# A change to a kernel

A Trainium2 kernel in Tile for eight cores. Each change is traced through the code before it is run; then its result is given, and at the end why.

## The inputs

From the reference program:

~~~python
kernel_name = 'mk_xattn_ffn_d1_seqx_r4_a789c2'
~~~

The reference program's inputs, by name, type and shape, before any split over the cores:

~~~text
x: bfloat16 [4, 512, 256]
ctx_1024: bfloat16 [4, 512, 256]
L0_xattn_Wq: bfloat16 [256, 256]
L0_xattn_bq: bfloat16 [256]
L0_xattn_Wo: bfloat16 [256, 256]
L0_xattn_bo: bfloat16 [256]
L0_ffn_gate_w: bfloat16 [8, 256]
L0_ffn_gate_b: bfloat16 [8]
L0_ffn_w1: bfloat16 [8, 256, 352]
L0_ffn_b1: bfloat16 [8, 352]
L0_ffn_w3: bfloat16 [8, 256, 352]
L0_ffn_b3: bfloat16 [8, 352]
L0_ffn_w2: bfloat16 [8, 352, 256]
L0_ffn_b2: bfloat16 [8, 256]
L0_ffn_sw1: bfloat16 [256, 352]
L0_ffn_sb1: bfloat16 [352]
L0_ffn_sw3: bfloat16 [256, 352]
L0_ffn_sb3: bfloat16 [352]
L0_ffn_sw2: bfloat16 [352, 256]
L0_ffn_sb2: bfloat16 [256]
~~~

## The kernel

This version passes the check below.

~~~python
from concourse import mybir
import concourse.bass as bass
from concourse.masks import make_identity
BF = mybir.dt.bfloat16
F32 = mybir.dt.float32
U32 = mybir.dt.uint32
I32 = mybir.dt.int32
AF = mybir.ActivationFunctionType
OP = mybir.AluOpType
AX = mybir.AxisListType
ENG = mybir.EngineType
EPS = 1e-5
NCH = 25
WARM = 5
GROUPS = [list(range(8))]
QLIM, KSCALE = 160.0, 0.4375
def input_shard_spec():
    return {
        "x": (("core_a", "core_b"), "hbm", None),
        "ctx_1024": (("core_a", "core_b"), None, None),
    }
def nosync(tc, a, b, why):
    tc.add_manual_dep(
        a.ins, b.ins.name,
        mybir.DependencyInfo(mybir.DependencyClass.NoSync, mybir.DependencyReason.DATA),
        reason=why,
    )
def kernel(tc, ins, outs):
    nc = tc.nc
    x, ctx = ins["x"], ins["ctx_1024"]
    Wq, bq, Wo, bo = (ins["L0_xattn_" + n] for n in ("Wq", "bq", "Wo", "bo"))
    P = {n: ins["L0_ffn_" + n] for n in ("gate_w", "gate_b", "w1", "b1", "w3", "b3", "w2", "b2", "sw1", "sb1", "sw3", "sb3", "sw2", "sb2")}
    out = outs[0]
    with (
        tc.sbuf_pool(name="cst", bufs=1) as cst,
        tc.sbuf_pool(name="wrk", bufs=2) as wrk,
        tc.psum_pool(name="ps", bufs=1) as ps,
    ):
        def T(shape, dt, name, pool=cst, **k):
            return pool.tile(shape, dt, name=name, **k)
        def SC(dt=F32):
            return scores.tile([128, 1024 if dt == F32 else 2048], dt, name="sc", tag="sc", bufs=2)
        def LB():
            return hidden.tile([128, 512], F32, name="lb", tag="lb", bufs=4)
        def FB(dt=F32):
            return ps.tile([128, 512 if dt == F32 else 1024], dt, name="fb", tag="fb", bufs=2)
        def MB(dt=F32):
            return ps.tile([128, 512 if dt == F32 else 1024], dt, name="mb", tag="mb", bufs=1)
        def OB(dt=F32):
            return ps.tile([128, 512 if dt == F32 else 1024], dt, name="ob", tag="ob", bufs=1)
        xs = T([128, 2, 256], BF, "xs")
        cx = T([128, 4, 256], BF, "cx")
        wq = T([128, 2, 256], BF, "wq")
        wo = T([128, 2, 256], BF, "wo")
        rq = T([2, 128], BF, "rq")
        rows = T([64, 128], BF, "rows")
        bob = T([128, 256], BF, "bob")
        gbb = T([128, 8], BF, "gbb")
        gw = T([8, 256], BF, "gw")
        b2a = T([128, 256], BF, "b2a")
        nc.scalar.dma_start(out=xs[:], in_=x[0].rearrange("(j p) d -> p j d", p=128))
        nc.sync.dma_start(out=cx[:], in_=ctx[0].rearrange("(j p) d -> p j d", p=128))
        nc.sync.dma_start(out=wq[:], in_=Wq[:, :].rearrange("(k p) d -> p k d", p=128))
        nc.sync.dma_start(out=rq[:], in_=bq[:].rearrange("(k p) -> k p", p=128))
        nc.scalar.preload_act_table_set("natural_log_exp_and_others")
        ident = T([128, 128], BF, "ident")
        make_identity(nc, ident[:])
        zero = T([128, 512], BF, "zero")
        nc.vector.memset(zero[:], 0.0)
        epst = T([128, 1], F32, "epst")
        nc.vector.memset(epst[:], EPS)
        mask = T([128, 8, 128], BF, "mask")
        nc.vector.memset(mask[:], 1.0)
        for hs in (0, 4):
            m = mask[:, hs:hs + 4, :]
            nc.gpsimd.affine_select(out=m, in_=m, compare_op=OP.is_ge, fill=0.0, base=-16 * hs,
                                    pattern=[[-16, 4], [0, 128]], channel_multiplier=1)
            nc.gpsimd.affine_select(out=m, in_=m, compare_op=OP.is_ge, fill=0.0, base=16 * hs + 15,
                                    pattern=[[16, 4], [0, 128]], channel_multiplier=-1)
        vaug = T([128, 4, 16, 17], BF, "vaug")
        nc.vector.memset(vaug[:, :, :, 16:17], 1.0)
        nc.vector.memset(rows[:], 0.0)
        nc.vector.memset(b2a[:], 0.0)
        ones = T([128, 128], BF, "ones")
        nc.vector.memset(ones[:], 1.0)
        ones16 = T([16, 128], BF, "ones16")
        nc.gpsimd.memset(ones16[:], 1.0)
        own = T([68, 4], BF, "own")
        nc.gpsimd.memset(own[:], 1.0)
        nc.gpsimd.affine_select(out=own[:], in_=own[:], compare_op=OP.is_ge, fill=0.0, base=0, pattern=[[-17, 4]], channel_multiplier=1)
        nc.gpsimd.affine_select(out=own[:], in_=own[:], compare_op=OP.is_ge, fill=0.0, base=16, pattern=[[17, 4]], channel_multiplier=-1)
        iota8 = T([128, 8], F32, "iota8")
        nc.gpsimd.iota(iota8[:], pattern=[[1, 8]], base=0, channel_multiplier=0, allow_small_or_imprecise_dtypes=True)
        w1 = T([128, 2, 3168], BF, "w1")
        w3 = T([128, 2, 3168], BF, "w3")
        w2 = T([128, NCH, 256], BF, "w2")
        nc.sync.dma_start(out=wo[:], in_=Wo[:, :].rearrange("(k p) d -> p k d", p=128))
        nc.sync.dma_start(out=bob[:], in_=bo[:].partition_broadcast(128))
        nc.sync.dma_start(out=gw[:], in_=P["gate_w"][:, :])
        for w, src in ((w1, "sw1"), (w3, "sw3")):
            nc.sync.dma_start(out=w[:, :, 2816:3168], in_=P[src][:, :].rearrange("(k p) h -> p k h", p=128))
        nc.sync.dma_start(out=rows[2:24, :], in_=P["b1"][:, :].flatten().rearrange("(c p) -> c p", p=128))
        nc.sync.dma_start(out=rows[24:26, :], in_=P["sb1"][0:256].rearrange("(c p) -> c p", p=128))
        nc.sync.dma_start(out=rows[26:27, 0:96], in_=P["sb1"][256:352].rearrange("(c p) -> c p", p=96))
        nc.sync.dma_start(out=rows[27:49, :], in_=P["b3"][:, :].flatten().rearrange("(c p) -> c p", p=128))
        nc.sync.dma_start(out=rows[49:51, :], in_=P["sb3"][0:256].rearrange("(c p) -> c p", p=128))
        nc.sync.dma_start(out=rows[51:52, 0:96], in_=P["sb3"][256:352].rearrange("(c p) -> c p", p=96))
        nc.sync.dma_start(out=gbb[:], in_=P["gate_b"][:].partition_broadcast(128))
        for e0 in (0, 2, 4, 6):
            for w, src in ((w1, "w1"), (w3, "w3")):
                for k in range(2):
                    nc.sync.dma_start(
                        out=w[:, k, e0 * 352:(e0 + 2) * 352].rearrange("p (e h) -> p e h", e=2),
                        in_=P[src][e0:e0 + 2, k * 128:(k + 1) * 128, :].rearrange("e p h -> p e h"),
                    )
        nc.sync.dma_start(out=w2[:, 22:24, :], in_=P["sw2"][0:256, :].rearrange("(c p) d -> p c d", p=128))
        nc.sync.dma_start(out=w2[0:96, 24, :], in_=P["sw2"][256:352, :])
        nc.sync.dma_start(out=b2a[0:8, :], in_=P["b2"][:, :])
        nc.sync.dma_start(out=b2a[8:9, :], in_=P["sb2"][:].unsqueeze(0))
        w2f = P["w2"][:, :, :].rearrange("e h d -> (e h) d")
        for a, b in ((0, 11), (11, 22)):
            nc.sync.dma_start(out=w2[:, a:b, :], in_=w2f[a * 128:b * 128, :].rearrange("(c p) d -> p c d", p=128))
        st = T([128, 2, 6], F32, "st")
        mv = T([128, 2, 2], F32, "mv")
        rstd = T([128, 2], F32, "rstd")
        xn = T([128, 2, 256], BF, "xn")
        xnT = [T([128, 2, 128], BF, f"xnT{j}") for j in range(2)]
        QT = [[T([128, 128], BF, f"QT{j}{c}") for c in range(2)] for j in range(2)]
        KT = [T([128, 512], BF, f"KT{c}") for c in range(2)]
        bqb = T([128, 2], BF, "bqb")
        bq32 = T([128, 2], F32, "bq32")
        Qb = [[[T([128, 4, 128], BF, f"Qb{j}{c}{h}") for h in range(2)] for c in range(2)] for j in range(2)]
        ctT = [T([128, 512], BF, f"ctT{k}") for k in range(2)]
        sqK = [T([128, 512], BF, f"sqK{c}") for c in range(2)]
        sqQ = [[T([128, 128], BF, f"sqQ{j}{c}") for c in range(2)] for j in range(2)]
        indK = T([128, 8], BF, "indK")
        gm = T([128, 1], F32, "gm")
        gf = T([128, 1], BF, "gf")
        gi = T([128, 1], I32, "gi")
        cB = T([128, 256], F32, "cB")
        xr = T([128, 2, 256], F32, "xr")
        U = [T([128, NCH, 128], BF, f"U{j}") for j in range(2)]
        H = [T([128, NCH, 128], BF, f"H{j}") for j in range(2)]
        rwp = [T([128, 128], BF, f"rwp{j}") for j in range(2)]
        x2 = [T([128, 256], F32, f"x2{j}") for j in range(2)]
        x2T = [T([128, 2, 128], BF, f"x2T{j}") for j in range(2)]
        rw = [T([128, 8], F32, f"rw{j}") for j in range(2)]
        rwT = [T([128, 128], BF, f"rwT{j}") for j in range(2)]
        biasT = T([128, 64], F32, "biasT")
        gwT = T([128, 2, 8], BF, "gwT")
        for j in range(2):
            nc.gpsimd.memset(U[j][:, 24, :], 0.0)
            nc.gpsimd.memset(rwp[j][:], 0.0)
            nc.gpsimd.memset(rwp[j][:, 8:9], 1.0)
        def xstats(j):
            nc.vector.bn_stats(st[:, j, :], xs[:, j, :])
        def xaggr(j):
            nc.vector.bn_aggr(mv[:, j, :], st[:, j, :])
        def xrstd(j):
            nc.scalar.activation(rstd[:, j:j + 1], mv[:, j, 1:2], AF.Ln, bias=epst[:])
            nc.scalar.activation(rstd[:, j:j + 1], rstd[:, j:j + 1], AF.Exp, scale=-0.5)
        def xnorm(j):
            nc.vector.tensor_scalar(xn[:, j, :], xs[:, j, :], mv[:, j, 0:1], rstd[:, j:j + 1], OP.subtract, OP.mult)
        def xtrans(j, bank=MB):
            p = bank(BF)
            for k in range(2):
                nc.tensor.transpose(p[:, k * 128:(k + 1) * 128], xn[:, j, k * 128:(k + 1) * 128], ident[:])
            nc.vector.tensor_copy(xnT[j][:].rearrange("p k t -> p (k t)"), p[:, 0:256])
        def qproj(j, c, pool):
            q = pool()
            for k in range(2):
                nc.tensor.matmul(q[:, 0:128], wq[:, k, c * 128:(c + 1) * 128], xnT[j][:, k, :], start=k == 0, stop=k == 1)
            nc.vector.tensor_scalar(QT[j][c][:], q[:, 0:128], bq32[:, c:c + 1], None, OP.add)
        def qmask(j, c, h, eng):
            eng.tensor_tensor(Qb[j][c][h][:], QT[j][c][:].unsqueeze(1).to_broadcast([128, 4, 128]),
                              mask[:, 4 * h:4 * h + 4, :], OP.mult)
        def kproj(c):
            kp = FB()
            for k in range(2):
                nc.tensor.matmul(kp[:], wq[:, k, c * 128:(c + 1) * 128], ctT[k][:], start=k == 0, stop=k == 1)
            return kp
        def vproj(t2, eng):
            vp = FB()
            for t in (2 * t2, 2 * t2 + 1):
                for k in range(2):
                    nc.tensor.matmul(vp[:, (t % 2) * 256:(t % 2) * 256 + 256], ctT[k][:, t * 128:(t + 1) * 128], wq[:, k, :], start=k == 0, stop=k == 1)
            (eng.copy if eng is nc.scalar else eng.tensor_copy)(
                vaug[:, 2 * t2:2 * t2 + 2, :, 0:16], vp[:].rearrange("p (t h d) -> p t h d", t=2, d=16))
        def gwt(bank):
            rps = bank(BF)
            for k in range(2):
                nc.tensor.transpose(rps[:, 8 * k:8 + 8 * k], gw[:, k * 128:(k + 1) * 128], ident[0:8, 0:8])
            nc.vector.tensor_copy(gwT[:], rps[:, 0:16].rearrange("p (k e) -> p k e", k=2))
        def biast(bank):
            rps = bank(BF)
            nc.tensor.transpose(rps[:, 0:64], rows[:], ident[0:64, 0:64])
            nc.vector.tensor_copy(biasT[:], rps[:, 0:64])
        def residual(bank):
            cbp = bank()
            for c in range(2):
                nc.tensor.matmul(cbp[:, 0:256], bqb[:, c:c + 1].to_broadcast([128, 128]), wo[:, c, :], start=c == 0, stop=c == 1)
            nc.vector.tensor_tensor(cB[:], cbp[:, 0:256], bob[:], OP.add)
            for j in range(2):
                nc.gpsimd.tensor_tensor(xr[:, j, :], xs[:, j, :], cB[:], OP.add)
        def guard_squares():
            for c in range(2):
                nc.vector.tensor_tensor(sqK[c][:], KT[c][:], KT[c][:], OP.mult)
                for j in range(2):
                    nc.vector.tensor_tensor(sqQ[j][c][:], QT[j][c][:], QT[j][c][:], OP.mult)
        def guard_flag(bank):
            gp = bank()
            for c in range(2):
                for t in range(4):
                    i = c * 4 + t
                    nc.tensor.matmul(gp[:, i * 8:(i + 1) * 8], sqK[c][:, t * 128:(t + 1) * 128], indK[:], start=True, stop=True)
                for j in range(2):
                    i = 8 + c * 2 + j
                    nc.tensor.matmul(gp[:, i * 8:(i + 1) * 8], sqQ[j][c][:], mask[:, :, 0], start=True, stop=True)
            nc.vector.tensor_reduce(gm[:], gp[:, 0:96], AX.X, OP.max)
            nc.vector.tensor_scalar(gf[:], gm[:], QLIM, None, OP.is_gt)
        def guard_sum(bank):
            gp = bank()
            nc.tensor.matmul(gp[:, 0:1], ones[:], gf[:], start=True, stop=True)
            nc.vector.tensor_copy(gi[:], gp[:, 0:1])
        att = {}
        def S(k):
            j, s, p2 = k // 8, (k % 8) // 2, k % 2
            c, h = s // 2, s % 2
            sc = SC()
            for i in range(2):
                t = 2 * p2 + i
                nc.tensor.matmul(sc[:, i * 512:(i + 1) * 512], KT[c][:, t * 128:(t + 1) * 128],
                                 Qb[j][c][h][:].rearrange("p h q -> p (h q)"), start=True, stop=True)
            att[k] = sc
        def E(k):
            j, s, p2 = k // 8, (k % 8) // 2, k % 2
            if p2 == 0:
                att["pt", j, s] = T([128, 4, 512], BF, "pt", wrk)
            pt = att["pt", j, s]
            nc.scalar.activation(pt[:, 2 * p2:2 * p2 + 2, :], att.pop(k)[:].rearrange("p (t n) -> p t n", t=2), AF.Exp, scale=0.25)
        def PV(k):
            j, s = k // 8, (k % 8) // 2
            if s == 0:
                att["o", j] = OB()
            ov = att["o", j][:, 0:272].rearrange("p (h d) -> p h d", d=17)
            pt = att.pop(("pt", j, s))
            for h in range(4):
                for t in range(4):
                    nc.tensor.matmul(ov[:, 4 * s + h, :], pt[:, t, h * 128:(h + 1) * 128], vaug[:, t, 4 * s + h, :],
                                     start=t == 0, stop=t == 3)
        def normalise(at, o):
            ov = o[:, 0:272].rearrange("p (h d) -> p h d", d=17)
            rs = T([128, 16], F32, "rs", wrk)
            nc.vector.reciprocal(rs[:], ov[:, :, 16])
            nc.vector.tensor_tensor(at[:].rearrange("p (h d) -> p h d", d=16), ov[:, :, 0:16],
                                    rs[:].unsqueeze(2).to_broadcast([128, 16, 16]), OP.mult)
        def finish_attention(j):
            at = att["at", j] = T([128, 256], BF, "at", wrk)
            normalise(at, att["o", j])
            with tc.If(unsafe > 0, preferred_fallthrough_block=False):
                mx = T([128, 16], F32, "mx", wrk)
                mb = T([128, 16], BF, "mb", wrk)
                mT = T([16, 128], BF, "mT", wrk)
                mm = T([16, 16, 128], BF, "mm", wrk)
                for h in range(16):
                    s = FB()
                    nc.tensor.matmul(s[:], Qb[j][h // 8][h // 4 % 2][:, h % 4, :], KT[h // 8][:], start=True, stop=True)
                    nc.vector.tensor_reduce(mx[:, h:h + 1], s[:], AX.X, OP.max)
                nc.vector.tensor_scalar(mb[:], mx[:], -1.0, None, OP.mult)
                tp = MB(BF)
                nc.tensor.transpose(tp[0:16, 0:128], mb[:], ident[:])
                nc.vector.tensor_copy(mT[:], tp[0:16, 0:128])
                nc.vector.tensor_tensor(mm[:], mT[:].unsqueeze(1).to_broadcast([16, 16, 128]),
                                        ident[0:16, 0:16].unsqueeze(2).to_broadcast([16, 16, 128]), OP.mult)
                o = OB()
                for s in range(4):
                    pm = T([128, 4, 512], BF, "pm", wrk, bufs=1)
                    wm = T([68, 4, 128], BF, "wm", wrk, bufs=1)
                    for t in range(4):
                        sc = FB()
                        nc.tensor.matmul(sc[:], KT[s // 2][:, t * 128:(t + 1) * 128],
                                         Qb[j][s // 2][s % 2][:].rearrange("p h q -> p (h q)"), start=True, stop=False)
                        nc.tensor.matmul(sc[:], ones16[:], mm[:, 4 * s:4 * s + 4, :].rearrange("p h q -> p (h q)"),
                                         start=False, stop=True)
                        nc.scalar.activation(pm[:, t, :], sc[:], AF.Exp, scale=0.25)
                    w = MB()
                    for t in range(4):
                        nc.tensor.matmul(w[0:68, :], vaug[:, t, 4 * s:4 * s + 4, :].rearrange("p h d -> p (h d)"), pm[:, t, :],
                                         start=t == 0, stop=t == 3)
                    nc.vector.tensor_tensor(wm[:], w[0:68, :].rearrange("p (h q) -> p h q", h=4),
                                            own[:].unsqueeze(2).to_broadcast([68, 4, 128]), OP.mult)
                    for h in range(4):
                        nc.tensor.matmul(o[:, 68 * s:68 * s + 68], wm[:, h, :], ident[0:68, 0:68], start=h == 0, stop=h == 3)
                normalise(at, o)
        def mid(j):
            def turn(dst, src):
                tp = MB(BF)
                for k in range(2):
                    nc.tensor.transpose(tp[:, k * 128:(k + 1) * 128], src[:, k * 128:(k + 1) * 128], ident[:])
                nc.vector.tensor_copy(dst[:].rearrange("p k t -> p (k t)"), tp[:, 0:256])
            at = att["at", j]
            aT = T([128, 2, 128], BF, "aT", wrk)
            turn(aT, at)
            yield "aT"
            op = MB()
            for k in range(2):
                nc.tensor.matmul(op[:, 0:256], aT[:, k, :], wo[:, k, :], start=k == 0, stop=k == 1)
            nc.vector.tensor_tensor(x2[j][:], op[:, 0:256], xr[:, j, :], OP.add)
            s2 = T([128, 6], F32, "s2", wrk)
            m2 = T([128, 2], F32, "m2", wrk)
            r2 = T([128, 1], F32, "r2", wrk)
            nc.vector.bn_stats(s2[:], x2[j][:])
            nc.vector.bn_aggr(m2[:], s2[:])
            yield "x2"
            nc.scalar.activation(r2[:], m2[:, 1:2], AF.Ln, bias=epst[:])
            att["exp"] = nc.scalar.activation(r2[:], r2[:], AF.Exp, scale=-0.5)
            yield "r2"
            x2n = T([128, 256], BF, "x2n", wrk)
            nc.vector.tensor_scalar(x2n[:], x2[j][:], m2[:, 0:1], r2[:], OP.subtract, OP.mult)
            xf = T([128, 256], F32, "xf", wrk)
            xl = T([128, 256], BF, "xl", wrk)
            xlT = T([128, 2, 128], BF, "xlT", wrk)
            nc.gpsimd.tensor_scalar(xf[:], x2[j][:], m2[:, 0:1], r2[:], OP.subtract, OP.mult)
            nc.gpsimd.tensor_tensor(xl[:], xf[:], x2n[:], OP.subtract)
            yield "x2n"
            turn(x2T[j], x2n)
            yield "x2T"
            turn(xlT, xl)
            yield "xlT"
            lg = MB()
            for n, (v, k) in enumerate([(v, k) for v in (x2T[j], xlT) for k in range(2)]):
                nc.tensor.matmul(lg[:, 0:8], v[:, k, :], gwT[:, k, :], start=n == 0, stop=n == 3)
            nm = T([128, 1], F32, "nm", wrk)
            ex = T([128, 8], F32, "ex", wrk)
            se = T([128, 1], F32, "se", wrk)
            sm = T([128, 8], F32, "sm", wrk)
            bi = T([128, 8], F32, "bi", wrk)
            t8 = T([128, 8], F32, "t8", wrk)
            i8 = T([128, 8], U32, "i8", wrk)
            f2 = T([128, 2], F32, "f2", wrk)
            r0 = T([128, 8], F32, "r0", wrk)
            nc.vector.tensor_reduce(nm[:], lg[:, 0:8], AX.X, OP.max, negate=True)
            yield "logits"
            if j == 0:
                nc.scalar.activation(ex[:], lg[:, 0:8], AF.Exp, bias=nm[:], accum_out=se[:])
                yield "ex"
            else:
                th = T([128, 8], F32, "th", wrk)
                nh = T([128, 1], F32, "nh", wrk)
                nc.vector.tensor_scalar(nh[:], nm[:], 0.5, None, OP.mult)
                a = nc.scalar.activation(th[:], lg[:, 0:8], AF.Tanh, bias=nh[:], scale=0.5)
                nosync(tc, a, att["exp"], "tanh table after the exps")
                yield "ex"
                nc.vector.tensor_scalar(ex[:], th[:], -1.0, 1.0, OP.mult, OP.add)
                yield
                nc.vector.reciprocal(ex[:], ex[:])
                yield
                nc.vector.scalar_tensor_tensor(ex[:], th[:], 1.0, ex[:], OP.add, OP.mult)
                yield
                nc.vector.tensor_reduce(se[:], ex[:], AX.X, OP.add)
                yield
            nc.vector.reciprocal(se[:], se[:])
            yield
            nc.vector.tensor_scalar(sm[:], ex[:], se[:], None, OP.mult)
            yield
            nc.vector.tensor_tensor(bi[:], sm[:], gbb[:], OP.add)
            yield
            nc.vector.max(t8[:], bi[:])
            yield
            nc.vector.max_index(i8[:], t8[:], bi[:])
            yield
            nc.vector.tensor_copy(f2[:], i8[:, 0:2])
            yield
            nc.vector.scalar_tensor_tensor(r0[:], iota8[:], f2[:, 0:1], sm[:], OP.is_equal, OP.mult)
            nc.vector.scalar_tensor_tensor(rw[j][:], iota8[:], f2[:, 1:2], sm[:], OP.is_equal, OP.mult)
            yield
            nc.vector.tensor_tensor(rw[j][:], rw[j][:], r0[:], OP.add)
            yield
            nc.vector.tensor_copy(rwp[j][:, 0:8], rw[j][:])
            yield
            tp = MB(BF)
            nc.tensor.transpose(tp[:, 0:128], rwp[j][:], ident[:])
            nc.vector.tensor_copy(rwT[j][:], tp[:, 0:128])
            att["rw"] = 1
            yield "rw"
        tails = []
        class Unit:
            def __init__(self, j, cs):
                self.j, self.cs = j, [(i, c, 96 if c == 24 else 128) for i, c in enumerate(cs)]
            def mm(self, bank, fold=False):
                self.b, self.a, self.fold = bank(), bank(), fold
                n, c0 = len(self.cs), self.cs[0][1]
                for wt, f in ((w3, self.b), (w1, self.a)):
                    pre = fold and wt is w1
                    if pre:
                        nc.tensor.matmul(f[:, 0:n * 128], rows[:], ident[0:64, 2 + c0:2 + c0 + n].unsqueeze(2).to_broadcast([64, n, 128]),
                                         start=True, stop=False)
                    for i, c, m in self.cs:
                        for k in range(2):
                            nc.tensor.matmul(f[0:m, i * 128:(i + 1) * 128], wt[:, k, c * 128:c * 128 + m],
                                             x2T[self.j][:, k, :], start=k == 0 and not pre,
                                             stop=k == 1 and (not pre or i == n - 1))
            def bias(self, eng):
                n = len(self.cs)
                self.tb = T([128, 4, 128], BF, "tb", wrk, bufs=6)
                for i, c, m in self.cs:
                    b, b3c = self.b[0:m, i * 128:(i + 1) * 128], biasT[0:m, 27 + c:28 + c]
                    if eng == "act":
                        nc.scalar.activation(self.tb[0:m, i, :], b, AF.Identity, bias=b3c)
                    else:
                        nc.vector.tensor_scalar(self.tb[0:m, i, :], b, b3c, None, OP.add)
            def prod(self):
                n, c0 = len(self.cs), self.cs[0][1]
                if self.fold:
                    nc.vector.tensor_tensor(U[self.j][:, c0:c0 + n, :], self.a[:, 0:n * 128].rearrange("p (c t) -> p c t", t=128),
                                            self.tb[:, 0:n, :], OP.mult)
                    return
                for i, c, m in self.cs:
                    nc.vector.scalar_tensor_tensor(U[self.j][0:m, c, :], self.a[0:m, i * 128:(i + 1) * 128], biasT[0:m, 2 + c:3 + c],
                                                   self.tb[0:m, i, :], OP.add, OP.mult)
        def silu(j, c0, c1):
            a = nc.scalar.activation(H[j][:, c0:c1, :], U[j][:, c0:c1, :], AF.Silu)
            nosync(tc, a, att["exp"], "silu table after the exps")
        cuts = {352 * e // 128: (352 * e % 128, i) for i, e in enumerate((1, 2, 3, 5, 6, 7))}
        w2lo = T([128, 6, 256], BF, "w2lo")
        w2hi = T([128, 6, 256], BF, "w2hi")
        def split_w2():
            for c, (r, i) in cuts.items():
                nc.gpsimd.affine_select(out=w2lo[:, i, :], in_=w2[:, c, :], compare_op=OP.is_ge, fill=0.0,
                                        base=r - 1, pattern=[[0, 256]], channel_multiplier=-1)
                nc.gpsimd.affine_select(out=w2hi[:, i, :], in_=w2[:, c, :], compare_op=OP.is_ge, fill=0.0,
                                        base=-r, pattern=[[0, 256]], channel_multiplier=1)
        fin = [T([128, 256], BF, f"fin{j}") for j in range(2)]
        def layer2(j, banks):
            z = MB()
            for c in (22, 23, 24):
                m = 96 if c == 24 else 128
                nc.tensor.matmul(z[:, 0:256], H[j][0:m, c, :], w2[0:m, c, :], start=c == 22, stop=False)
            nc.tensor.matmul(z[:, 0:256], rwT[j][:], b2a[:], start=False, stop=True)
            acc = T([128, 256], F32, "acc", wrk)
            nc.vector.tensor_tensor(acc[:], z[:, 0:256], x2[j][:], OP.add)
            yield
            for e in range(8):
                oe = banks[e % len(banks)]()
                lo, hi = 352 * e, 352 * (e + 1)
                parts = []
                for c in range(lo // 128, (hi + 127) // 128):
                    w = w2[:, c, :]
                    if c in cuts:
                        w = (w2hi if c * 128 < lo else w2lo)[:, cuts[c][1], :]
                    parts.append((c, w))
                oo = oe[:, 0:256]
                for n, (c, w) in enumerate(parts):
                    nc.tensor.matmul(oo, H[j][:, c, :], w, start=n == 0, stop=n == len(parts) - 1)
                nc.vector.scalar_tensor_tensor(fin[j][:] if e == 7 else acc[:], oo, rw[j][:, e:e + 1], acc[:], OP.mult, OP.add)
                yield
        every = [T([128, 8, 256], BF, f"every{j}") for j in range(2)]
        def send(j, fin):
            with tc.collective(replica_groups=GROUPS, shared_outs=[every[j][:]], sems=1) as cc:
                (recv,) = cc.sems
                cc.remote_dma_broadcast_einops(every[j][:], fin[:], remote_sem=recv, repeat="R p f -> S p R f")
                cc.wait_inc(recv, 16, acquire=[every[j][:]])
            nc.sync.dma_start(out=out[:].flatten_outer_dims().rearrange("(r j p) d -> p j r d", j=2, p=128)[:, j], in_=every[j][:])
        def run(g, n=1000):
            for _ in range(n):
                if next(g, "end") == "end":
                    return
        def until(g, mark):
            for m in g:
                if m == mark:
                    return
        ordered = tc.manual_schedule(engines={ENG.PE, ENG.Activation, ENG.DVE})
        ordered.__enter__()
        scores_pool = tc.psum_pool(name="scores", bufs=1)
        scores = scores_pool.__enter__()
        junk = SC()
        for i in range(WARM):
            nc.tensor.matmul(junk[:, 0:512], zero[:, 0:128], zero[:], start=True, stop=True)
        xstats(0)
        xaggr(0)
        ctp = [OB(BF), FB(BF)]
        for k in range(2):
            for t in range(4):
                nc.tensor.transpose(ctp[k][:, t * 128:(t + 1) * 128], cx[:, t, k * 128:(k + 1) * 128], ident[:])
        nc.scalar.copy(ctT[0][:], ctp[0][:, 0:512])
        nc.vector.tensor_copy(ctT[1][:], ctp[1][:, 0:512])
        xrstd(0)
        xstats(1)
        kp0 = kproj(0)
        xnorm(0)
        xtrans(0)
        nc.scalar.copy(KT[0][:], kp0[:])
        bp = OB(BF)
        nc.tensor.transpose(bp[:, 0:2], rq[:], ident[0:2, 0:2])
        xaggr(1)
        xrstd(1)
        nc.vector.tensor_copy(bq32[:], bp[:, 0:2])
        nc.vector.tensor_copy(bqb[:], bp[:, 0:2])
        qproj(0, 0, MB)
        qmask(0, 0, 0, nc.vector)
        kp1 = kproj(1)
        nc.scalar.copy(KT[1][:], kp1[:])
        vproj(0, nc.scalar)
        S(0)
        S(1)
        xnorm(1)
        qmask(0, 0, 1, nc.vector)
        E(0)
        E(1)
        vproj(1, nc.vector)
        qproj(0, 1, MB)
        xtrans(1, OB)
        qmask(0, 1, 0, nc.vector)
        S(2)
        E(2)
        S(3)
        E(3)
        qproj(1, 0, MB)
        qmask(1, 0, 0, nc.vector)
        qmask(1, 0, 1, nc.gpsimd)
        PV(1)
        S(4)
        E(4)
        qmask(0, 1, 1, nc.vector)
        qproj(1, 1, FB)
        qmask(1, 1, 0, nc.gpsimd)
        qmask(1, 1, 1, nc.gpsimd)
        S(5)
        E(5)
        nc.vector.tensor_scalar(indK[:], mask[:, :, 0], KSCALE, None, OP.mult)
        guard_squares()
        PV(3)
        residual(FB)
        S(6)
        E(6)
        guard_flag(MB)
        S(7)
        E(7)
        guard_sum(FB)
        PV(5)
        gwt(FB)
        S(8)
        E(8)
        biast(MB)
        unsafe = nc.values_load(gi[0:1, 0:1], engines=[ENG.PE, ENG.DVE, ENG.Activation], min_val=0, max_val=128)
        PV(7)
        S(9)
        E(9)
        finish_attention(0)
        m0 = mid(0)
        S(10)
        E(10)
        until(m0, "aT")
        until(m0, "x2")
        S(11)
        until(m0, "r2")
        E(11)
        PV(9)
        S(12)
        E(12)
        until(m0, "x2n")
        until(m0, "x2T")
        S(13)
        E(13)
        A = [Unit(0, cs) for cs in [(0, 1), (2, 3), (4, 5), (6, 7, 8), (9, 10, 11), (12, 13, 14), (15, 16, 17), (18, 19), (20, 21), (22, 23)]]
        A.append(Unit(0, (24,)))
        B = [Unit(1, cs) for cs in [(0, 1, 2), (3, 4, 5), (6, 7, 8), (9, 10, 11), (12, 13, 14), (15, 16, 17), (18, 19), (20, 21), (22, 23), (24,)]]
        A[0].mm(FB)
        A[0].bias("dve")
        S(14)
        E(14)
        PV(11)
        A[0].prod()
        A[1].mm(FB)
        A[1].bias("dve")
        S(15)
        E(15)
        A[1].prod()
        PV(13)
        until(m0, "xlT")
        until(m0, "logits")
        until(m0, "ex")
        A[2].mm(FB)
        PV(15)
        finish_attention(1)
        ordered.__exit__(None, None, None)
        scores_pool.__exit__(None, None, None)
        hidden_pool = tc.psum_pool(name="hidden", bufs=1)
        hidden = hidden_pool.__enter__()
        m1 = mid(1)
        with tc.high_priority():
            until(m1, "x2T")
        banks = [LB, LB, FB]
        nb = [0]
        def L1(u, fold=False):
            u.mm(banks[nb[0] % 3], fold)
            nb[0] += 1
            u.bias("act")
            u.prod()
        A[2].bias("act")
        A[2].prod()
        L1(A[3], True)
        L1(A[4], True)
        with tc.high_priority():
            run(m0)
        L1(A[5], True)
        L1(A[6], True)
        with tc.high_priority():
            run(m1)
        split_w2()
        for u in A[7:]:
            L1(u)
        l2a = layer2(0, (OB, MB))
        l2b = layer2(1, (OB, MB))
        silu(0, 22, 25)
        silu(0, 0, 6)
        L1(B[0])
        L1(B[1])
        silu(0, 6, 12)
        run(l2a, 2)
        L1(B[2])
        silu(0, 12, 17)
        L1(B[3])
        run(l2a, 2)
        silu(0, 17, 22)
        L1(B[8])
        L1(B[9])
        L1(B[4])
        run(l2a, 2)
        silu(1, 22, 25)
        silu(1, 0, 6)
        L1(B[5])
        run(l2a, 1)
        L1(B[6])
        silu(1, 6, 12)
        L1(B[7])
        run(l2a)
        silu(1, 12, 17)
        silu(1, 17, 22)
        run(l2b)
        hidden_pool.__exit__(None, None, None)
        send(0, fin[0])
        send(1, fin[1])
~~~

## The check

Each version is built for the chip and then run in the instruction-level simulator with its race detector on. The run must end, and the outputs must be finite and agree with the reference within bounds. A version can fail by a data race, a semaphore race, a deadlock, NaN or inf, wrong values, a read of memory that it has not written, or a refusal by the build. The simulator fills memory that was never written with NaN and refuses most reads of bytes that still belong to an earlier tile. Tile gives a tile its slot at its first write; tiles of one tag take their slots in the order in which the code first writes them, while other ready work may be reordered; a deadlock over slots is found when the kernel is built.

## Change 1, to the kernel above

~~~diff
--- before.py
+++ after.py
@@ -235,7 +235,7 @@
         def E(k):
             j, s, p2 = k // 8, (k % 8) // 2, k % 2
             if p2 == 0:
-                att["pt", j, s] = T([128, 4, 512], BF, "pt", wrk)
+                att["pt", j, s] = T([128, 4, 512], BF, "pt", wrk, bufs=3)
             pt = att["pt", j, s]
             nc.scalar.activation(pt[:, 2 * p2:2 * p2 + 2, :], att.pop(k)[:].rearrange("p (t n) -> p t n", t=2), AF.Exp, scale=0.25)
         def PV(k):
@@ -387,22 +387,28 @@
         class Unit:
             def __init__(self, j, cs):
                 self.j, self.cs = j, [(i, c, 96 if c == 24 else 128) for i, c in enumerate(cs)]
+            def half(self, f, wt, pre):
+                n, c0 = len(self.cs), self.cs[0][1]
+                if pre:
+                    nc.tensor.matmul(f[:, 0:n * 128], rows[:], ident[0:64, 2 + c0:2 + c0 + n].unsqueeze(2).to_broadcast([64, n, 128]),
+                                     start=True, stop=False)
+                for i, c, m in self.cs:
+                    for k in range(2):
+                        nc.tensor.matmul(f[0:m, i * 128:(i + 1) * 128], wt[:, k, c * 128:c * 128 + m],
+                                         x2T[self.j][:, k, :], start=k == 0 and not pre,
+                                         stop=k == 1 and (not pre or i == n - 1))
+            def mb(self, bank):
+                self.b = bank()
+                self.half(self.b, w3, False)
+            def ma(self, bank, fold=False):
+                self.a, self.fold = bank(), fold
+                self.half(self.a, w1, fold)
             def mm(self, bank, fold=False):
-                self.b, self.a, self.fold = bank(), bank(), fold
-                n, c0 = len(self.cs), self.cs[0][1]
-                for wt, f in ((w3, self.b), (w1, self.a)):
-                    pre = fold and wt is w1
-                    if pre:
-                        nc.tensor.matmul(f[:, 0:n * 128], rows[:], ident[0:64, 2 + c0:2 + c0 + n].unsqueeze(2).to_broadcast([64, n, 128]),
-                                         start=True, stop=False)
-                    for i, c, m in self.cs:
-                        for k in range(2):
-                            nc.tensor.matmul(f[0:m, i * 128:(i + 1) * 128], wt[:, k, c * 128:c * 128 + m],
-                                             x2T[self.j][:, k, :], start=k == 0 and not pre,
-                                             stop=k == 1 and (not pre or i == n - 1))
+                self.mb(bank)
+                self.ma(bank, fold)
             def bias(self, eng):
                 n = len(self.cs)
-                self.tb = T([128, 4, 128], BF, "tb", wrk, bufs=6)
+                self.tb = T([128, 3, 128], BF, "tb", wrk, bufs=8)
                 for i, c, m in self.cs:
                     b, b3c = self.b[0:m, i * 128:(i + 1) * 128], biasT[0:m, 27 + c:28 + c]
                     if eng == "act":
@@ -548,70 +554,86 @@
         E(9)
         finish_attention(0)
         m0 = mid(0)
+        until(m0, "aT")
         S(10)
         E(10)
-        until(m0, "aT")
         until(m0, "x2")
         S(11)
-        until(m0, "r2")
         E(11)
         PV(9)
         S(12)
+        until(m0, "r2")
         E(12)
         until(m0, "x2n")
-        until(m0, "x2T")
         S(13)
         E(13)
-        A = [Unit(0, cs) for cs in [(0, 1), (2, 3), (4, 5), (6, 7, 8), (9, 10, 11), (12, 13, 14), (15, 16, 17), (18, 19), (20, 21), (22, 23)]]
-        A.append(Unit(0, (24,)))
+        until(m0, "x2T")
+        S(14)
+        E(14)
+        A = [Unit(0, cs) for cs in [(c, c + 1) for c in range(0, 24, 2)] + [(24,)]]
         B = [Unit(1, cs) for cs in [(0, 1, 2), (3, 4, 5), (6, 7, 8), (9, 10, 11), (12, 13, 14), (15, 16, 17), (18, 19), (20, 21), (22, 23), (24,)]]
         A[0].mm(FB)
         A[0].bias("dve")
-        S(14)
-        E(14)
         PV(11)
         A[0].prod()
+        S(15)
+        E(15)
         A[1].mm(FB)
         A[1].bias("dve")
-        S(15)
-        E(15)
         A[1].prod()
         PV(13)
         until(m0, "xlT")
         until(m0, "logits")
         until(m0, "ex")
         A[2].mm(FB)
+        A[2].bias("dve")
         PV(15)
         finish_attention(1)
-        ordered.__exit__(None, None, None)
+        m1 = mid(1)
         scores_pool.__exit__(None, None, None)
         hidden_pool = tc.psum_pool(name="hidden", bufs=1)
         hidden = hidden_pool.__enter__()
-        m1 = mid(1)
-        with tc.high_priority():
-            until(m1, "x2T")
+        A[3].mm(LB)
+        A[3].bias("act")
+        A[2].prod()
+        A[4].mb(LB)
+        until(m1, "aT")
+        A[4].ma(LB)
+        A[4].bias("act")
+        run(m0, 3)
+        A[5].mb(FB)
+        until(m1, "x2")
+        A[3].prod()
+        A[5].ma(FB)
+        A[5].bias("act")
+        A[6].mm(LB)
+        until(m1, "r2")
+        A[4].prod()
+        until(m1, "x2n")
+        A[6].bias("act")
+        A[5].prod()
+        A[7].mb(LB)
+        until(m1, "x2T")
+        ordered.__exit__(None, None, None)
         banks = [LB, LB, FB]
         nb = [0]
+        A[7].ma(LB)
+        A[7].bias("act")
+        A[7].prod()
         def L1(u, fold=False):
             u.mm(banks[nb[0] % 3], fold)
             nb[0] += 1
             u.bias("act")
             u.prod()
-        A[2].bias("act")
-        A[2].prod()
-        L1(A[3], True)
-        L1(A[4], True)
         with tc.high_priority():
             run(m0)
-        L1(A[5], True)
-        L1(A[6], True)
-        with tc.high_priority():
             run(m1)
+        A[6].prod()
         split_w2()
-        for u in A[7:]:
+        for u in A[8:]:
             L1(u)
         l2a = layer2(0, (OB, MB))
-        l2b = layer2(1, (OB, MB))
+        l2b = layer2(1, (OB, MB, FB, FB))
         silu(0, 22, 25)
         silu(0, 0, 6)
         L1(B[0])
~~~

### Trace

1. Hunks in order.
 - `E`: tag "pt" in `wrk` goes from 2 to 3 slots of [128,4,512] bf16.
 - `Unit.mm` is split into `half`, `mb`, `ma`; "tb" goes from 6 × [128,4,128] to 8 × [128,3,128].
 - Schedule after `finish_attention(0)`: the stages "aT", "r2", "x2T", S/E(14) and S/E(15) move.
 - `A` becomes twelve pairs plus `(24,)`. `A[2].bias("dve")` enters the ordered region.
 - `scores_pool` closes and `hidden_pool` opens inside the ordered region. `A[3]` to `A[7]` interleave with `m1` on LB (4 banks), FB (2), MB (1).
 - `A[6].prod()` comes after `run(m0)` and `run(m1)`, and the fold calls vanish. `l2b` rotates over (OB, MB, FB, FB).

2. Space. "pt" grows by 128-partition rows of 4·512·2 = 4096 bytes, one slot. "tb" was 6·1024 = 6144 bytes and is 8·768 = 6144. The large constants (`w1`, `w3` 25344 together, `w2` 12800, `U` and `H` 25600, `Qb` 8192, `every` 8192) and the rest come to about 120 KiB, and `wrk` to about 40 KiB. The Trainium skill's page on SBUF gives roughly 208 KiB usable, so the margin is wide. PSUM is unchanged: fb 2, mb 1, ob 1, then 4 for either `sc` (2 × 2 banks) or `lb`, so 8.

3. "tb" shape: can a unit have four chunks? `A` has at most 2 and `B` at most 3, and the writes are `self.tb[0:m, i, :]` with i ≤ 2. The third index bound holds.

4. Does `half` compute what `mm` did? `mb` passes `w3`, False. The first matmul has `start=k == 0`, the second `stop=k == 1`, per column range, as before. `ma` passes `w1, fold` and sets `self.fold`, which `prod` reads. Every unit reaches `ma` before `prod`: `A[4]`, `A[5]`, `A[7]` call it separately, the others through `mm`. Without fold, `prod` adds `biasT[0:m, 2 + c:3 + c]`, so the w1 bias that fold supplied through `rows` is still added once.

5. Coverage of `U[0]`. Pair n covers chunks 2n and 2n+1. `A[0]` to `A[7]` cover 0–15, each with one `prod`; `A[8:]` covers 16–23 and 24. `silu(0, 22, 25)` follows all of these. No chunk is left unwritten. Chunk 24 writes 96 partitions over the earlier zero memset.

6. "pt" slots. Creation order is (0,0)…(0,3), (1,0) at E(8), (1,1) at E(10), (1,2) at E(12), (1,3) at E(14). At E(14) the live ones are (1,1) until PV(11) and (1,2) until PV(13); (1,0) was read by PV(9), which is earlier on PE. Three slots hold all three live tiles, so ACT does not even wait for PV(11).

7. Score banks against the moved `m0` stages. S(12) needs E(10), S(13) needs E(11), S(14) needs E(12), S(15) needs E(13). ACT order is E(10), E(11), r2, E(12). Does r2 wait on something PE issues after S(14)? It needs `m2`, from DVE, from `op`, whose PE matmuls stand before S(11). The "aT" transposes precede S(10) and need only `at`. PE's x2T transposes need `x2n`, from r2, all earlier. There is no backward edge. `A[0].mm` reads `x2T[0]` after `until(m0, "x2T")`.

8. FB across `finish_attention(1)`. `A[2].mm(FB)` takes both FB banks, b2 and a2. `A[2].bias("dve")` releases b2 before the If. `A[2].prod()` comes after the If in DVE order, so a2 stays held throughout it. The If body writes `s = FB()` 16 times and `sc = FB()` 16 times. Does any pair of these live at once? Each `s` is written by one matmul and read by `tensor_reduce`; each `sc` is written by two matmuls and read by the Exp before the next is created. One bank serves them serially. This closes if the slot is taken from whatever is free, as the allocator's free pool gives it; a strict rotation would instead wait for `A[2].prod` behind the If and deadlock. The free pool is what governs, so this remains the sharpest place but not a shown fault.

9. MB and OB in that If. `lg` of `m0` is read by `nm` and by the Exp of "ex", both ahead of it. `normalise(at, att["o", 1])` is OB's last outside reader and precedes `o = OB()`. Both banks are free.

10. Swap of pools inside the ordered region. The first LB writes land in banks of `sc`. Their last readers are E(14) and E(15) on ACT, issued before `PV(15)`; the LB write waits for those releases, and neither Exp depends on `A[3]`. Tile records that dependency as memory release, so PE does not write under an ACT read.

11. LB order: b3, a3, b4, a4, b6, a6, b7, a7.
 - b6 takes b3's bank after `A[3].bias("act")`.
 - a6 takes b4's bank after `A[4].bias`, or a3's after `A[3].prod`.
 - b7 takes the remaining one of those two.
 - a7 needs a further one: a4 after `A[4].prod`, or b6 after `A[6].bias`.

 Could DVE stall before `A[3].prod`? Ahead of it stand `A[2].prod`, the aT copy, three `m0` steps and the `x2` chain. The last needs `op` on PE, issued before `A[5].ma` and `A[6].mm`. PE work between the aT transposes and `op` is `A[4].ma` (fresh LB) and `A[5].mb` (FB, b2's bank, or a2's after `A[2].prod`). No cycle. `A[5].ma` needs the second FB bank, freed by `A[2].prod`, already earlier on DVE.

12. Rest of the region. ACT runs bias 3, 4, 5, r2, bias 6; r2 needs only `m2`. DVE runs `A[4].prod`, `x2n`, `A[5].prod`, the x2T copy; the transposes stand after b7 on PE, whose bank comes from step 11. `run(m0, 3)` after "ex" does the reciprocal, `sm` and `bi`; the yields are None, so `run` does not stop early. `gbb` and `iota8` are loaded long before.

13. MB order for `m1`: aT, `op`, x2T, then `m0`'s `rwp` transpose, then xlT, `lg`, and `m1`'s transpose. `m0`'s transpose depends only on its own DVE chain. Each MB tile has a DVE or ACT reader emitted before the next.

14. Late `A[6].prod`. It holds a6 and tb6 past `run(m1)`. tb tiles 0–7 have eight slots, and `A[8]` reuses tb0, long read. `A[8]`'s LB banks can come from b6, b7 and a7; `A[6].prod` needs only `a6`, `tb` and `biasT`. It writes chunks 12–13 before `silu(0, 12, 17)`.

15. `att["exp"]`. `until(m1, "r2")` rebinds it inside the region; the tanh and the silus later order after it on ACT. The edge points forward.

16. `l2b` on FB: all `B` units are emitted before `run(l2b)`, and each `oe` is one group `n == 0` to last, read by one `scalar_tensor_tensor`. Two extra banks alter overlap only; `acc` still chains e = 0 to 7.

17. Weighing. No operand changed engine class illegally: DVE reading PSUM for `A[2].bias` has one PSUM tensor and an SBUF scalar. No unordered access or lost chunk appeared. The riskiest new access is the If's FB tiles with a2 still live, closed by `A[2].bias("dve")` ahead of `finish_attention(1)`, which leaves one bank to recycle. The forecast is a pass, with a build-time slot deadlock as the residual risk.

Verdict before the run: it passes the check (chance of passing: 83 in 100).

### Result

The version deadlocked.

~~~text
concourse.bass_interp.DeadlockException: Deadlock detected!
Tile fb_866 (needed by I-861, BassTileConditionalBlock from kernel.py::260) is waiting for a slot of tag 'fb' (without tag= or offset=, a tile's tag is its name) of pool 'ps' (bufs=2); only 1 of that tag's slots is held (by fb_833), but this control-flow block can't start until as many are free as its body uses.
If the tiles on a line above must be live at the same time, raise bufs= for their tag or give some of them another tag.
Core 0, ins I-1040, InstMatmult from kernel.py::397 deadlocked waiting for instruction I-861, BassTileConditionalBlock from kernel.py::260 to start in instruction I-1040
Core 0, ins I-1041, InstMatmult from kernel.py::397 deadlocked waiting for instruction I-1040, InstMatmult from kernel.py::397 to start in instruction I-1041
Core 0, ins I-1042, InstMatmult from kernel.py::397 deadlocked waiting for instruction I-1041, InstMatmult from kernel.py::397 to start in instruction I-1042
Core 0, ins I-1047, InstMatmult from kernel.py::397 deadlocked waiting for instruction I-1046, InstMatmult from /opt
~~~

## Trying a fix

The message says that the conditional block I-861 needs fb_866 and cannot start until as many fb slots are free as its body uses; fb_833 holds one of the two. Both `s = FB()` and `sc = FB()` rotate over two slots in that body, so both must be free. `A[2].bias("dve")` frees b2, but a2, likely fb_833, is freed only by `A[2].prod()`, which the change places after `finish_attention(1)` inside the ordered region. DVE therefore holds the product behind the block, and the block waits for the product's release. I-1040, likely the first matmul of `A[3]`, queues behind it. Step 8 saw the held bank but took one bank as enough. A repair must read a2 before the block; moving the product directly after its bias does so without more PSUM. The block's MB and OB banks are already released.

~~~diff
--- before.py
+++ after.py
@@ -588,4 +588,5 @@
         A[2].mm(FB)
         A[2].bias("dve")
+        A[2].prod()
         PV(15)
         finish_attention(1)
@@ -596,5 +597,4 @@
         A[3].mm(LB)
         A[3].bias("act")
-        A[2].prod()
         A[4].mb(LB)
         until(m1, "aT")
~~~

Before the second block DVE now reads b2 and a2, whose matmuls stand earlier on PE, so both fb slots come free. `A[5]` then finds two free slots too. No tile or byte is added. The LB order still closes: bias 3, `A[3].prod()`, bias 4 and `A[4].prod()` free slots ahead of their users. The remaining risk is a second fault in the pool swap or late products, which the first run never reached. Chance of passing: 86 in 100.

The patched version passed the check.

The pass confirms that reading a2 before the second block frees the slot it lacked, and that the pool swap and the late products hold no second fault the check finds; it was not run on a chip. It does not prove which tile fb_833 was. The sentence that a repair must read a2 before the block is too strict: as long as the block's body uses both `fb` slots, a2 must not hold one of them at the block, and calling `A[2].ma(FB)` only after the block, which was not run, would meet that too. The patch cures the fault. It gives up the place of `A[2].prod()` behind `A[3].mm(LB)`: on DVE the normalisation of j = 1 now follows that product.

## Why change 1 failed

The deciding rule is in the message: a control-flow block starts only when the slots that its body takes for tiles first written in it are free, here both of `fb`, however briefly each tile lives in it. In the passing kernel `A[2].bias("act")` and `A[2].prod()` came after `ordered.__exit__`. They were outside the fixed order of the engines, so both could be scheduled before the block.

On a chip. The build stops while the instructions are being ordered, so no program exists and nothing reaches a chip.

The trace in hindsight. Step 8 named the right place and went wrong. It said "One bank serves them serially" and "The free pool is what governs", treating the tiles in the If as ordinary allocations, each taking a slot as it comes. Tile schedules an If as a discrete unit, so the slots that its body takes for tiles first written in it have to be free before it starts. The body's 32 `FB()` calls use both slots of `bufs=2`. The step wrote down the deadlock itself, as the case of a rotation that waits "for `A[2].prod` behind the If", then dismissed it.

Step 11's "No cycle" took `A[2].prod` as able to run and looked only after the block. Step 17 repeated the false closure with "leaves one bank to recycle"; the patched version leaves two. The figures of step 2 for the changed tags recount correctly: 6144 bytes for "tb" both ways and 4096 for the added "pt" slot.

To carry over. When a tile in PSUM or SBUF is written before an If or another control-flow block and its last reader is ordered after it, count the slots of that tile's tag that the body takes for tiles first written in it, and check that as many can be free before the block starts, without counting on one slot being recycled inside it.
